# A change to a kernel

A Trainium2 kernel in raw Bass. Each change is traced through the code before it is run; then its result is given, and at the end why.

## The inputs

The reference program's inputs, by name, type and shape:

~~~text
x: float32 [3327, 128]
adj: float32 [3327, 3327]
L0_gnn_W: float32 [128, 128]
L0_gnn_b: float32 [128]
L1_gnn_Wq: float32 [1024, 128]
L1_gnn_Wk: float32 [1024, 128]
L1_gnn_Wv: float32 [1024, 128]
L1_gnn_Wo: float32 [128, 1024]
L2_gnn_W: float32 [128, 128]
L2_gnn_b: float32 [128]
L3_gnn_weight: float32 [128, 128]
L3_gnn_att_src: float32 [1, 128]
L3_gnn_att_dst: float32 [1, 128]
~~~

## The kernel

This version passes the check below. Parts that the changes do not touch are left out, as marked.

~~~python
from contextlib import ExitStack
import concourse.bass as bass
from concourse import mybir
F32 = mybir.dt.float32
F32R = mybir.dt.float32r
I32 = mybir.dt.int32
ALU = mybir.AluOpType
ACT = mybir.ActivationFunctionType
AX = mybir.AxisListType
P = 128
N = 3327
F = 128
BLOCKS = -(-N // P)
NP = BLOCKS * P
FULL = (BLOCKS - 1) * P
LAST = N - FULL
HALF = BLOCKS // 2
HEADS = 8
BATCHES = 128
QCOLS = HEADS * F
VG = HEADS + 1
SCALE = float(F) ** -0.5
EPS = 1e-5
BANK = 512
SPLITS = 2
PARTS = SPLITS * HEADS
# ... lines 27 to 32 stand in the diff
PART_BUFS = 3
NAT_BUFS = 4
TURN_BUFS = 3
EDGE_LOADS = 3
TILE_BUFS = 3
ACC_BUFS = 3
O_BUFS = 6
DEN_COLS = 6 * P
ACT_SCALES, ROOT_AFTER = 5, 4
LEAK = 0.2
CHUNKS = ((24, 2), (0, 8), (8, 8), (16, 8))
ACROSS = 8
WIDTH = ACROSS * P
SHARE = WIDTH // 4
DVE_SLOTS = 2
ADJ_SLOTS = BLOCKS + 2
PHASES = ((0, 6), (1, 64), (0, 5), (2, 64), (0, 5), (3, 64))
# ... lines 50 to 53 left out
HIGH, BOUND, ADJ_BOUND = 30.0, 40.0, 5.0
# ... lines 55 to 57 left out
ROUND = 1.0001
POOL_BLOCKS = (0, 3, 6, 9, 13, 16, 19, 22)
SETS = ((1, 2), (4, 5), (7, 8), (10, 11, 12), (14, 15), (17, 18), (20, 21), (23, 24, 25))
RING = 4
class Chain:
    def __init__(self, eng, sem):
        self.eng, self.sem, self.n = eng, sem, 0
# ... lines 65 to 68 left out
class Memory:
    def __init__(self, nc, stack):
        self.nc, self.stack, self.used = nc, stack, []
        stack.callback(self.clear)
    def clear(self):
        if self.used:
            self.nc.clear_and_free_semaphores(self.used)
            self.nc.all_engine_barrier()
    def sb(self, name, shape, dt=F32):
        return self.stack.enter_context(self.nc.sbuf_tensor(name, list(shape), dt))
    def sem(self, name):
        self.used.append(self.nc.alloc_semaphore(name))
        return self.used[-1]
    def sems(self, name, n):
        return [self.sem(f"{name}{k}") for k in range(n)]
# ... lines 84 to 93 left out
class RowNorm:
    def __init__(self, mem, name, group):
        self.group = group
        self.stats, self.moments = mem.sb(name + "_stats", [P, BLOCKS, 6]), mem.sb(name + "_moments", [P, BLOCKS, 2])
        self.var, self.rstd, self.tmp = (mem.sb(f"{name}_{x}", [P, BLOCKS]) for x in ("var", "rstd", "tmp"))
        self.var_ready, self.root_ready, self.normed = (mem.sem(f"{name}_{x}") for x in (
            "var_ready", "root_ready", "normed"))
# ... lines 101 to 104 left out
    def moments_of(self, nc, link, x, t):
# ... lines 106 to 113 left out
        v.tensor_scalar(self.columns(self.var, t), var, EPS, None, ALU.add).then_inc(self.var_ready, 1)
    def root(self, nc, act, t):
        act.wait_ge(self.var_ready, t + 1)
        nc.scalar.activation(self.columns(self.rstd, t), self.columns(self.var, t), ACT.Sqrt).then_inc(self.root_ready, 1)
    def scale(self, nc, dve, link, x, t):
# ... lines 119 to 124 left out
class Layer:
    def __init__(self, mem, name):
        self.w = mem.sb(name + "w", [P, F])
        self.z = mem.sb(name + "z", [P, BLOCKS, F])
        self.tile = [mem.sb(f"{name}tile{b}", [P, BLOCKS, P]) for b in range(TILE_BUFS)]
        self.w_loaded, self.loaded = mem.sem(name + "w_loaded"), mem.sems(name + "loaded", TILE_BUFS)
    def load(self, sp, adj_t, i, begin=0):
        b = i % TILE_BUFS
        sp.dma_start(self.tile[b][:, begin:BLOCKS, :].rearrange("p j q -> p (j q)"),
                     adj_t[i][:, begin:BLOCKS, :].rearrange("p j q -> p (j q)")).then_inc(self.loaded[b], LOAD)
class Projection:
    def __init__(self, mem):
        self.x_t = mem.sb("qkv_x_t", [P, NP])
        self.x_two = mem.sb("qkv_x_two", [P, BLOCKS // 2, 2, P])
        self.w_t = mem.sb("wqkv_t", [P, 3 * HEADS * P])
def adjacency_phase(nc, keep, x_in, w0, b0, b2, att_src, att_dst, adj, adj_t, factors, o_rows, layer, proj):
    regular = adj[0:FULL].rearrange("(i p) m -> i p m", p=P)
    flat_t = adj_t.rearrange("i p j q -> i p (j q)")
    with ExitStack() as stack:
        mem = Memory(nc, stack)
# ... lines 145 to 155 left out
        loaded = mem.sems("adj_loaded", NAT_BUFS)
        padded, last_zeroed = mem.sem("adj_padded"), mem.sem("adj_last_zeroed")
        summed, squared = mem.sem("adj_summed"), mem.sem("adj_squared")
        turned, copied = mem.sems("half_turned", 2), mem.sems("half_copied", 2)
        made = mem.sem("g0made")
        stored, kept = mem.sems("adj_stored", TURN_BUFS), mem.sems("g0kept", TURN_BUFS)
# ... lines 162 to 167 left out
        per = len(POOL_BLOCKS) // 2
        block = stack.enter_context(nc.Block())
        def bank(h):
            begin, end, at = halves[h]
# ... lines 172 to 177 left out
        def _(sp):
            def load(i):
                b = i % NAT_BUFS
                if i < BLOCKS - 1:
                    sp.dma_start(nat[b][:, 0:N], regular[i]).then_inc(loaded[b], LOAD)
                else:
                    sp.wait_ge(last_zeroed, 1)
                    sp.dma_start(nat[b][0:112, 0:N], adj[FULL:FULL + 112]).then_inc(loaded[b], LOAD)
                    sp.dma_start(nat[b][112:LAST, 0:N], adj[FULL + 112:N]).then_inc(loaded[b], LOAD)
# ... lines 187 to 228 left out
        def _(pe):
            def turn(s, h, of):
                begin, end, at = halves[h]
# ... lines 232 to 236 left out
            def project(s, h):
                begin, end, at = halves[h]
# ... lines 239 to 276 left out
        def _(act):
            for i in range(BLOCKS):
# ... lines 279 to 297 left out
                for h in range(2):
                    of = POOL_BLOCKS[per * h]
# ... lines 300 to 380 left out
def first_phase(nc, keep, adj_t, weights, layer, proj):
    x, z, deg = keep.x, layer.z, keep.deg0
    pairs, upper = BLOCKS // 2, BLOCKS - 1
    with ExitStack() as stack:
        mem = Memory(nc, stack)
# ... lines 386 to 389 left out
        acc_ready, done, rooted = (mem.sem("g0" + n) for n in ("acc_ready", "done", "rooted"))
# ... lines 391 to 399 left out
        def w_bank(n):
            at = BANK * (ACC_BUFS + 1 + n % w_banks)
# ... lines 402 to 410 left out
        def _(pe):
# ... lines 412 to 418 left out
            for i in range(BLOCKS):
# ... lines 420 to 429 left out
                if 0 <= n < w_sets:
# ... lines 431 to 433 left out
                    for k in range(BANK // P):
                        of, h = divmod(n * BANK // P + k, HEADS)
# ... lines 436 to 475 left out
def projection_phase(nc, keep, proj, parts_of, norms_of, v_ext):
    x_t, w_t = proj.x_t, proj.w_t.rearrange("p (n h c) -> p n h c", n=3, h=HEADS)
    with ExitStack() as stack:
        mem = Memory(nc, stack)
# ... lines 480 to 483 left out
        ones_set, padded = mem.sem("v_ones_set"), mem.sem("qkv_padded")
        projected, rounded, squared = mem.sem("qk_projected"), mem.sem("qk_rounded"), mem.sem("qk_squared")
        rested, normed = mem.sem("qk_rested"), mem.sem("qk_normed")
        stored = mem.sems("qk_stored", PART_BUFS)
# ... lines 488 to 490 left out
        rows = 2 * P
# ... lines 492 to 497 left out
        def part(b, s, odd):
            return parts[b][:, s, :, odd, :].bitcast(F32R)
        def v_bank(h, rows):
            at = BANK * (6 + h % 2)
# ... lines 502 to 508 left out
        def _(sp):
            for u in range(units):
                i, b = u // 2, u % PART_BUFS
                at = slice(rows * P * i, rows * P * (i + 1))
                sp.wait_ge(rested, 2 * u + 2)
                sp.dma_start(parts_of[u % 2][:, at].rearrange("a (r k) -> r a k", k=2 * P),
                             parts[b][:, :, :, :, :].rearrange("p s h o c -> p (s h) (o c)")).then_inc(stored[b], LOAD)
                sp.wait_ge(normed, 2 * u + 2)
                sp.dma_start(norms_of[u % 2][at].rearrange("(r k) -> r k", k=2 * P),
                             norm[b][:, :, :].rearrange("p o c -> p (o c)")).then_inc(stored[b], LOAD)
# ... lines 519 to 528 left out
            for b in range(PART_BUFS):
                sp.wait_ge(stored[b], len(range(b, units, PART_BUFS)) * 2 * LOAD)
# ... lines 531 to 533 left out
        def _(pe):
            pe.wait_ge(padded, 2)
            for u in range(units):
                for odd in range(2):
                    n = 2 * u + odd
                    if n >= 3:
                        pe.wait_ge(rested, n - 2)
# ... lines 541 to 554 left out
        def _(act):
            act.wait_ge(ones_set, 2)
            for u in range(units):
                b = u % PART_BUFS
                if u >= PART_BUFS:
                    act.wait_ge(stored[b], u // PART_BUFS * 2 * LOAD)
                for odd in range(2):
                    n = 2 * u + odd
                    act.wait_ge(projected, n + 1)
                    nc.scalar.activation(part(b, 0, odd), by_head(slot(n)), ACT.Copy).then_inc(rounded, 1)
                    if n >= 2:
                        act.wait_ge(normed, n - 1)
                    nc.scalar.activation(square[odd][:, :, :].rearrange("p h c -> p (h c)"), slot(n), ACT.Square
                                         ).then_inc(squared, 1)
# ... lines 569 to 578 left out
        def _(pool):
            for b in range(2):
                nc.gpsimd.memset(v_rows[b][:, :, HEADS:VG], 1.0).then_inc(ones_set, 1)
        @block.vector
        def _(dve):
            v = nc.vector
            v.memset(proj.x_two[:, units // 2 - 1, 1, P - 1:P], 0.0).then_inc(padded, 1)
            v.memset(x_t[:, N:NP], 0.0).then_inc(padded, 1)
            for u in range(units):
                b = u % PART_BUFS
                if u >= PART_BUFS:
                    dve.wait_ge(stored[b], u // PART_BUFS * 2 * LOAD)
                for odd in range(2):
                    n = 2 * u + odd
                    dve.wait_ge(rounded, n + 1)
                    dve.wait_ge(squared, n + 1)
                    v.tensor_tensor(part(b, 1, odd), by_head(slot(n)), part(b, 0, odd), ALU.subtract).then_inc(rested, 1)
                    v.reduce_sum(norm[b][:, odd, :], square[odd][:, :, :].rearrange("p h c -> p c h"), AX.X
                                 ).then_inc(normed, 1)
def by_batch(parts):
    return bass.AP(parts.tensor, 0, [[N, BATCHES], [GROUPS, PARTS], [1, NP]])
def load_k(sp, tile, row, k_d, sem):
    for a in range(SPLITS):
        sp.dma_start(tile[row + PARTS * a:row + PARTS * (a + 1), :], k_d).then_inc(sem, LOAD)
def load_q(sp, tile, row, n, q_d, sem):
    for a in range(KROWS // HEADS):
# ... lines 605 to 616 stand in the diff
        row_top = top.rearrange("p (i d) -> p i d", d=BATCHES)
        padded, loaded = mem.sem("max_padded"), mem.sems("max_loaded", 2)
        nat_loaded, nat_scaled = mem.sem("max_nat_loaded"), mem.sem("max_nat_scaled")
        scored, maxed = mem.sems("max_scored", 8), mem.sems("max_maxed", 8)
        topped, top_turned, top_copied = mem.sems("max_topped", 2), mem.sem("max_top_turned"), mem.sem("max_top_copied")
        ps = keep.ps
        pairs = BATCHES // 2
        blocks_of = [(j, min(4, 24 - j)) for j in range(0, 24, 4)] + [(24, 1), (25, 1)]
        block = stack.enter_context(nc.Block())
# ... lines 626 to 631 stand in the diff
                sp.dma_start(nat[0:112, 0:N], adj[bass.ds(i * P, 112)]).then_inc(nat_loaded, LOAD)
                sp.dma_start(nat[112:127, 0:N], adj[bass.ds(i * P + 112, 15)]).then_inc(nat_loaded, LOAD)
                last_row = nc.s_assert_within(i * P + (P - 1) - i // (BLOCKS - 1), P - 1, N - 1,
                                              skip_runtime_bounds_check_because="i // 25 is 1 for the last i alone")
                sp.dma_start(nat[127:P, 0:N], adj[bass.ds(last_row, 1)]).then_inc(nat_loaded, LOAD)
                with sp.Fori(0, pairs) as t:
                    for b in range(2):
                        d = 2 * t + b
                        sp.wait_ge(topped[b], i * pairs + t)
                        load_k(sp, k_tile[b], 0, k_of[d], loaded[b])
                        load_q(sp, q_tile[b], 0, P, q_of[d, :, bass.ds(i * P, P)], loaded[b])
        @block.tensor
        def _(pe):
            with pe.Fori(0, BLOCKS) as i:
                with pe.Fori(0, pairs) as t:
                    for b in range(2):
                        pe.wait_ge(loaded[b], (i * pairs + t + 1) * ((K_LOADS + Q_LOADS) * LOAD))
# ... lines 649 to 659 left out
        def _(pool):
            nc.gpsimd.memset(nat[:, N:NP], 0.0).then_inc(padded, 1)
        @block.scalar
        def _(act):
            act.wait_ge(padded, 1)
            with act.Fori(0, BLOCKS) as i:
                act.wait_ge(nat_loaded, (i + 1) * (3 * LOAD))
                nc.scalar.activation(nat[:, :], nat[:, :], ACT.Copy, scale=2.0 / SCALE).then_inc(nat_scaled, 1)
        @block.vector
        def _(dve):
            v = nc.vector
            with dve.Fori(0, BLOCKS) as i:
                with dve.Fori(0, pairs) as t:
                    for b in range(2):
# ... lines 674 to 678 left out
                        for s, (j, n) in enumerate(blocks_of):
                            cols = n * P if j < BLOCKS - 1 else LAST
# ... lines 681 to 688 left out
                            v.tensor_tensor_reduce(
                                out=junk[s % 2][:, 0:cols], in0=ps[:, BANK * s:BANK * s + cols],
                                in1=nat[:, P * j:P * j + cols], scale=1.0, scalar=-3.0e38, op0=ALU.add,
                                op1=ALU.max, accum_out=segs[b][:, s:s + 1]).then_inc(maxed[s], 1)
                        for s in range(8):
                            dve.wait_ge(maxed[s], ready)
                        v.reduce_max(row_top[:, bass.ds(i, 1), bass.ds(2 * t + b, 1)].rearrange("p a d -> p (a d)"),
                                     segs[b][:, :], AX.X).then_inc(topped[b], 1)
# ... lines 697 to 718 stand in the diff
            link = Chain(dve, chain)
# ... lines 720 to 732 stand in the diff
            link(v.tensor_tensor(small[:, 0:1], small[:, 0:1], small[:, 1:2], ALU.mult))
# ... lines 734 to 768 stand in the diff
    def __init__(self, mem, adj_t, factors):
        self.adj_t, self.factors = adj_t, factors
        self.tile = mem.sb("adj_ring", [P, ADJ_SLOTS * WIDTH])
        self.loaded = mem.sems("adj_ring_loaded", BLOCKS)
    def base(self, p):
        return AHEAD * (p // 2) % ADJ_SLOTS
    def slot(self, p, j):
        if many(PHASES[p][0]) > 1:
            return (self.base(p) - FEW_BACK + j // 4) % ADJ_SLOTS
        return (self.base(p) + j) % ADJ_SLOTS
    def block(self, p, j):
        width = CHUNKS[PHASES[p][0]][1] * P
        at = WIDTH * self.slot(p, j) + (width * (j % 4) if width < WIDTH else 0)
        return self.tile[:, at:at + width]
    def keys(self, p):
        starts = [WIDTH * ((self.base(p) - back) % ADJ_SLOTS) for back in KEYS_BACK]
        return [self.tile[:, at:at + NP] for at in starts]
    def load(self, sp, p, j, factored):
        first, nb = CHUNKS[PHASES[p][0]]
        of = self.adj_t[first:first + nb, :, j, :]
        if factored and j in POOL_BLOCKS:
            of = self.factors[first:first + nb, :, POOL_BLOCKS.index(j), :]
        sp.dma_start(self.block(p, j).rearrange("p (i q) -> p i q", q=P), of.rearrange("i p q -> p i q")
# ... lines 792 to 799 stand in the diff
    shift_of = q_shift.rearrange("s d n -> d s n")
    name = f"a{len(pool_blocks)}_"
    units = 2 * BLOCKS
    by_pool = [j in pool_blocks for j in range(BLOCKS)]
    n_pool = len(pool_blocks)
    n_dve = BLOCKS - n_pool
    pool_rank = [sum(by_pool[:j]) for j in range(BLOCKS)]
    dve_rank = [j - pool_rank[j] for j in range(BLOCKS)]
    rows_of = [P] * (BLOCKS - 1) + [LAST]
    if n_pool:
# ... lines 810 to 827 left out
    first_scored = min(range(BLOCKS), key=lambda j: (scored_at(j), j))
    last_phase = len(PHASES) - 1
    chunk_of = [c for c, _ in PHASES]
    pairs_before = [sum(n for _, n in PHASES[:p]) for p in range(len(PHASES) + 1)]
    first_of = [2 * sum(n for c, n in PHASES[:p] if c == chunk_of[p]) for p in range(len(PHASES))]
    per_load = (K_LOADS + Q_LOADS + 1) * LOAD
    def loads_of(p):
        several = many(chunk_of[p]) > 1
# ... lines 836 to 852 stand in the diff
            "added", "sums_exped", "scores_exped", "multiplied", "batch_summed"))
# ... lines 854 to 860 stand in the diff
        def score_place(j):
            return 2 * BANK * (DVE_SLOTS if by_pool[j] else dve_rank[j] % DVE_SLOTS)
        def score(j):
            return ps[:, score_place(j):score_place(j) + WIDTH]
        def sums_of(k):
            b, j = divmod(k, BLOCKS)
            return dve_probs[(b * n_sets + set_of[j]) % slots][:, 0:len(sets[set_of[j]]) * WIDTH]
        def probs(k):
            b, j = divmod(k, BLOCKS)
            if by_pool[j]:
                return pool_probs[(b * n_pool + pool_rank[j]) % pool_slots][:, :]
            n = sets[set_of[j]].index(j)
            return sums_of(k)[:, n * WIDTH:(n + 1) * WIDTH]
        def beside(p, flat):
            return flat.rearrange("p (g q) -> p g q", g=4) if many(chunk_of[p]) > 1 else flat
        def adj_of(p, j):
            block = ring.block(p, j)
            return block.unsqueeze(1).to_broadcast([P, 4, SHARE]) if many(chunk_of[p]) > 1 else block
        block = stack.enter_context(nc.Block())
# ... lines 880 to 902 stand in the diff
                return BATCHES - many(c) - many(c) * d
            def load_v(c, v_at, b):
                if many(c) == 1:
                    sp.dma_start(v_tile[b][:, 0, :, :].rearrange("p j h -> p (j h)"), v_of[v_at]).then_inc(v_loaded[b], LOAD)
                else:
                    sp.dma_start(v_tile[b][:, :, :, :].rearrange("p g j h -> p g (j h)"),
                                 v_of[bass.ds(v_at, 4)].rearrange("g p x -> p g x")).then_inc(v_loaded[b], LOAD)
            def used(p, js):
                done = 2 * pairs_before[p + 1] - 1
                for j in js:
                    if by_pool[j]:
                        sp.wait_ge(multiplied, done * n_pool + pool_rank[j] + 1)
                    else:
                        sp.wait_ge(added, done * n_dve + dve_rank[j] + 1)
            def all_scored(done):
                sp.wait_ge(scores_ready[False], done * n_dve)
                if n_pool:
                    sp.wait_ge(scores_ready[True], done * n_pool)
            def all_stored(g):
                if g:
                    sp.wait_ge(stored[1 - g % 2], (g // 2 + g % 2) * per_store)
            def store(p, ready, d, b):
                c = chunk_of[p]
                sp.wait_ge(acc_read, ready)
                for g in range(4):
                    batch, at = (d, CHUNKS[c][0] * P + SHARE * g) if many(c) == 1 else (4 * d + g, CHUNKS[c][0] * P)
                    sp.dma_start(o_of[batch, :, at:at + SHARE], o_tile[b][32 * g:32 * g + VG, :]).then_inc(stored[b], LOAD)
            def next_blocks(p, js):
                for j in js:
                    sp.wait_ge(ring.loaded[j], ring.ready(p, n_pool > 0))
                    ring.load(sp, p + 1, j, n_pool > 0)
            def values(p, u):
                load_v(chunk_of[p], v_of_unit(chunk_of[p], first_of[p] + u), u % 2)
# ... lines 936 to 943 left out
            def many_steady(p):
                begin = pairs_before[p]
                with sp.Fori(0, PHASES[p][1] - 1) as t:
                    for b in range(2):
# ... lines 948 to 952 left out
                        sp.wait_ge(stored[1 - b], stores)
# ... lines 954 to 991 left out
            def next_of_few(p, j):
                sp.wait_ge(ring.loaded[j], ring.ready(p, n_pool > 0))
                ring.load(sp, p + 1, j, n_pool > 0)
            def to_many(p):
# ... lines 996 to 1006 left out
                values(p + 1, 0)
                store(p, done, d - 2, 0)
                for k in range(2, FEW_SLOTS):
                    used(p, range(4 * k, min(4 * k + 4, BLOCKS)))
                    next_blocks(p, (AHEAD + k,))
                all_stored(done - 1)
                all_scored(done)
                load(p + 1, 1, 1)
                next_blocks(p, range(keys_from + KEYS_SLOTS, BLOCKS))
# ... lines 1016 to 1024 stand in the diff
                    ring.load(sp, 0, j, False)
                    sp.wait_ge(ring.loaded[j], ring.ready(0, False))
            for p in range(last_phase):
                if many(chunk_of[p]) > 1:
                    few_steady(p)
                    to_many(p)
                else:
                    many_steady(p)
# ... lines 1033 to 1035 left out
            for n in (2, 1):
                all_stored(done - n)
                store(last_phase, done - n + 2, 2 * PHASES[last_phase][1] - n, n % 2)
            for b in range(2):
                sp.wait_ge(stored[b], pairs_before[-1] * per_store)
        @block.tensor
        def _(pe):
            def scores(k, p, unit, pair, begun):
                of, j = divmod(k, BLOCKS)
                b = of % 2
# ... lines 1046 to 1052 stand in the diff
                elif begun or of or dve_rank[j] >= DVE_SLOTS:
                    pe.wait_ge(added, (unit + of) * n_dve + (dve_rank[j] + 1 - DVE_SLOTS))
# ... lines 1055 to 1061 stand in the diff
                                               q_tile[b][row:row + SCORE_ROWS, half * n:half * (n + 1)].bitcast(F32R),
                                               start=True, stop=True)
                ins.then_inc(scores_ready[by_pool[j]], 1)
            def weigh(k, p, unit, pair):
                of, j = divmod(k, BLOCKS)
                b = of % 2
                several = many(chunk_of[p]) > 1
                if by_pool[j]:
                    pe.wait_ge(multiplied, (unit + of) * n_pool + (pool_rank[j] + 1))
                else:
                    pe.wait_ge(sums_exped, (unit + of) * n_sets + (set_of[j] + 1))
                if j == first_weighed:
                    pe.wait_ge(v_loaded[b], (pair + of // 2 + 1) * LOAD)
                    pe.wait_ge(acc_read, unit + of)
# ... lines 1076 to 1109 left out
        def _(act):
            nc.scalar.activation(warm[:, :], keep.ones[:, :], ACT.Exp)
            with act.Fori(0, pairs_before[-1]) as pair:
                for k in range(units):
                    b, j = divmod(k, BLOCKS)
                    unit = pair * 2 + b
                    if by_pool[j]:
                        act.wait_ge(scores_ready[True], unit * n_pool + (pool_rank[j] + 1))
                        nc.scalar.activation(probs(k), score(j), ACT.Exp, scale=SCALE).then_inc(scores_exped, 1)
                    elif j == sets[set_of[j]][-1]:
                        act.wait_ge(added, unit * n_dve + (dve_rank[j] + 1))
                        nc.scalar.activation(sums_of(k), sums_of(k), ACT.Exp, scale=2.0).then_inc(sums_exped, 1)
        @block.gpsimd
        def _(pool):
            def multiply(p, pair, first):
                for k in range(units):
                    b, j = divmod(k, BLOCKS)
                    if by_pool[j]:
                        if first and b == 0:
                            pool.wait_ge(ring.loaded[j], ring.ready(p, True))
                        pool.wait_ge(scores_exped, (pair * 2 + b) * n_pool + (pool_rank[j] + 1))
                        nc.gpsimd.tensor_tensor(beside(p, probs(k)), beside(p, probs(k)), adj_of(p, j),
                                                ALU.mult).then_inc(multiplied, 1)
# ... lines 1133 to 1139 left out
        def _(dve):
# ... lines 1141 to 1144 left out
            def add(p, pair, first):
                for k in range(units):
                    b, j = divmod(k, BLOCKS)
                    unit = pair * 2 + b
                    if not by_pool[j]:
                        if first and b == 0:
                            dve.wait_ge(ring.loaded[j], ring.ready(p, n_pool > 0))
                        dve.wait_ge(scores_ready[False], unit * n_dve + (dve_rank[j] + 1))
                        v.scalar_tensor_tensor(
                            out=beside(p, probs(k)), in0=beside(p, score(j)), scalar=SCALE / 2, in1=adj_of(p, j),
                            op0=ALU.mult, op1=ALU.add).then_inc(added, 1)
                    if j == FINISH_AT:
                        finish(1 - b, unit)
            v.memset(ps[:, BANK * 6:], 1.0).then_inc(cleared, 1)
# ... lines 1159 to 1164 left out
            dve.wait_ge(stored[1], (pairs_before[-1] - 1) * per_store)
            finish(1, 2 * pairs_before[-1])
class Edge:
    def __init__(self, mem):
        self.w, self.w_t = mem.sb("e_w", [P, F]), mem.sb("e_w_t", [P, F])
        self.att, self.by_dst = mem.sb("e_att", [P, P]), mem.sb("e_by_dst", [P, P])
        self.h = mem.sb("e_h", [P, BLOCKS, F])
        self.dst = mem.sb("e_dst", [P, NP])
        self.src = mem.sb("e_src", [P, BLOCKS])
        self.nat = [mem.sb(f"e_nat{b}", [P, NP]) for b in range(EDGE_LOADS)]
        self.w_loaded, self.loaded = mem.sem("e_w_loaded"), mem.sems("e_loaded", EDGE_LOADS)
    def load(self, sp, adj, i):
        b = i % EDGE_LOADS
        if i < BLOCKS - 1:
            sp.dma_start(self.nat[b][:, 0:N], adj[P * i:P * (i + 1)]).then_inc(self.loaded[b], LOAD)
        else:
            sp.dma_start(self.nat[b][0:112, 0:N], adj[FULL:FULL + 112]).then_inc(self.loaded[b], LOAD)
            sp.dma_start(self.nat[b][112:LAST, 0:N], adj[FULL + 112:N]).then_inc(self.loaded[b], LOAD)
def output_phase(nc, keep, wo, o_rows, adj_t, w2, second):
    x = keep.x
    rows = o_rows.rearrange("h (i r c) -> i r h c", r=P, c=P)
    pairs = BLOCKS // 2
    with ExitStack() as stack:
        mem = Memory(nc, stack)
# ... lines 1189 to 1196 left out
        loaded = mem.sems("o_loaded", O_BUFS)
# ... lines 1198 to 1218 left out
        def _(pe):
# ... lines 1220 to 1241 left out
            for t in range(pairs):
                for i in (2 * t, 2 * t + 1):
# ... lines 1244 to 1246 left out
                    for h in range(HEADS):
                        at = QCOLS * (i % 2) + P * h
                        ins = nc.tensor.transpose(ps[:, at:at + P], o[i % O_BUFS][:, h, :], keep.ident[:, :])
                    ins.then_inc(turned, 1)
                for i in (2 * t, 2 * t + 1):
# ... lines 1252 to 1254 left out
                    at = BANK * (4 + i % 2)
# ... lines 1256 to 1285 left out
        def _(dve):
            v = nc.vector
            link = Chain(dve, chain)
            def divide(i):
                row = o[i % O_BUFS]
# ... lines 1291 to 1303 left out
            for t in range(pairs):
# ... lines 1305 to 1307 left out
                for i in (2 * t, 2 * t + 1):
                    dve.wait_ge(projected, i + 1)
                    at = BANK * (4 + i % 2)
# ... lines 1311 to 1322 left out
        mem = Memory(nc, stack)
# ... lines 1324 to 1445 left out
def edge_phase(nc, keep, adj, out, edge):
    x, h, dst, src, nat = keep.x, edge.h, edge.dst, edge.src, edge.nat
    with ExitStack() as stack:
        mem = Memory(nc, stack)
# ... lines 1450 to 1473 left out
        half = 4 * BANK
# ... lines 1475 to 1492 left out
        def _(pe):
            pe.wait_ge(padded, EDGE_LOADS + 2)
            for i in range(BLOCKS):
                rows, begin, end = rows_of[i], i == 0, i == BLOCKS - 1
# ... lines 1497 to 1524 left out
        def _(act):
            a = nc.scalar
            act.wait_ge(src_ready, 1)
            for i in range(BLOCKS):
# ... lines 1529 to 1532 left out
                a.activation(edges[i % 2][:, :], edges[i % 2][:, :], ACT.Exp, bias=low_src[:, i:i + 1],
                             scale=1.0 - LEAK).then_inc(exped, 1)
            act.wait_ge(weighed, BLOCKS)
            a.activation(z_t[:, 0:half], ps[:, 0:half], ACT.Copy).then_inc(z_copied, 1)
            for t in range(2):
                norm.root(nc, act, t)
                act.wait_ge(shift_ready, t + 1)
                for i in by_act[t]:
                    ins = a.activation(x[:, i, :], x[:, i, :], ACT.Identity, bias=shift[:, i:i + 1],
                                       scale=norm.rstd[:, i:i + 1])
                ins.then_inc(act_scaled, 1)
        @block.gpsimd
        def _(pool):
            for b in range(EDGE_LOADS):
                nc.gpsimd.memset(nat[b][:, N:NP], 1.0).then_inc(padded, 1)
# ... lines 1548 to 1550 left out
        def _(dve):
            v = nc.vector
            link = Chain(dve, chain)
            v.tensor_scalar(low_src[:, :], src[:, :], LEAK, None, ALU.mult).then_inc(src_ready, 1)
            dve.wait_ge(padded, EDGE_LOADS + 2)
            loads = [0] * EDGE_LOADS
            for i in range(BLOCKS):
                b, rows = i % 2, rows_of[i]
# ... lines 1559 to 1561 left out
                dve.wait_ge(edge.loaded[i % EDGE_LOADS], loads[i % EDGE_LOADS])
                if i >= 2:
                    dve.wait_ge(summed, i - 1)
                v.tensor_tensor(tau[b][0:rows, :], edges[b][0:rows, :], nat_i[0:rows, :], ALU.mult).then_inc(tau_ready, 1)
# ... lines 1566 to 1568 left out
                v.tensor_tensor(both[b][0:rows, :], tau[b][0:rows, :], nat_i[0:rows, :], ALU.mult).then_inc(both_ready, 1)
# ... lines 1570 to 1575 left out
            v.tensor_copy(den_rows[:, :], ps[:, NP:8 * BANK]).then_inc(den_copied, 1)
            v.tensor_copy(z_t[:, half:NP], ps[:, half:NP]).then_inc(z_copied, 1)
# ... lines 1578 to 1580 left out
            v.reciprocal(den[:, 4 * DEN_COLS // P:BLOCKS], ps[:, NP + 1:NP + 1 + rest // P]).then_inc(den_read, 1)
            dve.wait_ge(den_read, 2)
            def join(i):
                dve.wait_ge(z_turned, min((i // 4 + 1) * 4, BLOCKS))
                v.scalar_tensor_tensor(out=x[:, i, :], in0=ps[:, P * i:P * (i + 1)], scalar=den[:, i:i + 1],
                                       in1=x[:, i, :], op0=ALU.mult, op1=ALU.add).then_inc(joined, 1)
# ... lines 1587 to 1610 left out
class Kept:
    def __init__(self, mem):
        self.ps = mem.stack.enter_context(mem.nc.psum_tensor("ps", [P, 8 * BANK], F32))
        self.x = mem.sb("x", [P, BLOCKS, F])
        self.ident = mem.sb("ident", [P, P])
        self.ones = mem.sb("ones", [P, 1])
        self.bias0, self.bias2 = mem.sb("bias0", [P, F]), mem.sb("bias2", [P, F])
        self.att_src, self.att_dst = mem.sb("att_src", [P, F]), mem.sb("att_dst", [P, 1])
        self.rowsum, self.squares = mem.sb("rowsum", [P, BLOCKS]), mem.sb("squares", [P, BLOCKS])
        self.deg0, self.deg2 = mem.sb("deg0", [P, BLOCKS]), mem.sb("deg2", [P, BLOCKS])
def program(nc, x, adj, w0, b0, wq, wk, wv, wo, w2, b2, w3, att_src, att_dst, out):
# ... lines 1622 to 1624 left out
    q_parts, k_parts = scratch("q_parts", (PARTS, GROUPS)), scratch("k_parts", (PARTS, GROUPS))
    q_norms, k_norms = scratch("q_norms", (GROUPS,)), scratch("k_norms", (GROUPS,))
    q_shift = scratch("q_shift", (SPLITS, BATCHES, NP))
    factors = scratch("factors", (BLOCKS, P, len(POOL_BLOCKS), P))
    v_ext, o_rows = scratch("v_ext", (2 * P, VROWS, VG)), scratch("o_rows", (VG, GROUPS))
    with ExitStack() as stack:
        keep = Kept(Memory(nc, stack))
        with ExitStack() as begin:
            proj = Projection(Memory(nc, begin))
            with ExitStack() as layer:
                first = Layer(Memory(nc, layer), "g0")
                adjacency_phase(nc, keep, x, w0, b0, b2, att_src, att_dst, adj, adj_t, factors, o_rows, first, proj)
                first_phase(nc, keep, adj_t, (wq, wk, wv), first, proj)
            projection_phase(nc, keep, proj, (q_parts, k_parts), (q_norms, k_norms), v_ext)
# ... lines 1639 to 1658 stand in the diff
                second = Layer(Memory(nc, layer), "g2")
                output_phase(nc, keep, wo, o_rows, adj_t, w2, second)
                second_phase(nc, keep, adj_t, adj, w3, second, edge)
            edge_phase(nc, keep, adj, out, edge)
INPUTS = ("x", "adj", "L0_gnn_W", "L0_gnn_b", "L1_gnn_Wq", "L1_gnn_Wk", "L1_gnn_Wv", "L1_gnn_Wo", "L2_gnn_W",
          "L2_gnn_b", "L3_gnn_weight", "L3_gnn_att_src", "L3_gnn_att_dst")
def kernel(**inputs):
    import numpy as np
    import concourse.bacc as bacc
# ... lines 1668 to 1678 left out
~~~

## The check

Each version is built for the chip and then run in the instruction-level simulator with its race detector on. The run must end, and the outputs must be finite and agree with the reference within bounds. A version can fail by a data race, a semaphore race, a deadlock, NaN or inf, wrong values, a read of memory that it has not written, or a refusal by the build. The simulator fills memory that was never written with NaN and refuses most reads of bytes that still belong to an earlier tile.

## Change 1, to the kernel above

~~~diff
--- before.py
+++ after.py
@@ -27,6 +27,8 @@
 KROWS = SPLITS * PARTS
 SCORE_ROWS = KROWS + SPLITS
 LOWER = P // 2
+HALVES_OF_ROWS = ((LOWER, 512), (0, 0))
+FIRST_BLOCKS = 6
 GROUPS = NP * P
 VROWS = NP + 2
 LOAD = 16
@@ -605,12 +607,38 @@
         s = a // SPLITS
         sp.dma_start(tile[row + HEADS * a:row + HEADS * (a + 1), 0:n], q_d[HEADS * s:HEADS * (s + 1)]).then_inc(sem, LOAD)
 K_LOADS, Q_LOADS = SPLITS, KROWS // HEADS
-def row_max_phase(nc, keep, adj, k_parts, q_parts, top, k_rows):
+class Rows:
+    def __init__(self, mem, k_parts, q_parts):
+        self.k_of, self.q_of = by_batch(k_parts), by_batch(q_parts)
+        self.k = [mem.sb(f"a_k{b}", [P, NP]) for b in range(2)]
+        self.q = [mem.sb(f"a_q{b}", [P, WIDTH // 2]) for b in range(2)]
+        self.loaded = [mem.sems(f"a_loaded{b}_", 2) for b in range(2)]
+        self.shift_stored = mem.sem("a_shift_stored")
+    def given(self, ring, p, d, b, tiles):
+        c = PHASES[p][0]
+        at, half = CHUNKS[c][0] * P, WIDTH // 2
+        for (row, bank), sem in zip(HALVES_OF_ROWS, self.loaded[b]):
+            if many(c) == 1:
+                first = at + (half if bank else 0)
+                yield row, sem, d, self.k[b], self.q[b][:, :], slice(first, first + half)
+            else:
+                for n in tiles:
+                    yield (row, sem, 4 * d + (2 if bank else 0) + n, (self.k[b], ring.keys(p)[b])[n],
+                           self.q[b][:, SHARE * n:SHARE * (n + 1)], slice(at, at + SHARE))
+    def load(self, sp, ring, p, d, b, tiles=(0, 1)):
+        for row, sem, batch, k_to, q_to, cols in self.given(ring, p, d, b, tiles):
+            load_k(sp, k_to, row, self.k_of[batch], sem)
+            load_q(sp, q_to, row, cols.stop - cols.start, self.q_of[batch, :, cols], sem)
+    def load_shift(self, sp, ring, shift_of, p, d, b, tiles=(0, 1)):
+        for row, sem, batch, _, q_to, cols in self.given(ring, p, d, b, tiles):
+            sp.dma_start(q_to[row + KROWS:row + SCORE_ROWS, 0:cols.stop - cols.start], shift_of[batch, :, cols]
+                         ).then_inc(sem, LOAD)
+def row_max_phase(nc, keep, adj, k_parts, q_parts, top, rows):
     k_of, q_of = by_batch(k_parts), by_batch(q_parts)
     with ExitStack() as stack:
         mem = Memory(nc, stack)
         nat = mem.sb("max_nat", [P, NP])
-        k_tile = [k_rows[b][0:KROWS, :] for b in range(2)]
+        k_tile = [rows.k[b][0:KROWS, :] for b in range(2)]
         q_tile = [mem.sb(f"max_q{b}", [KROWS, P]) for b in range(2)]
         junk = [mem.sb(f"max_junk{b}", [P, BANK]) for b in range(2)]
         segs = [mem.sb(f"max_segs{b}", [P, 8]) for b in range(2)]
@@ -626,6 +654,8 @@
         @block.sync
         def _(sp):
             sp.wait_ge(padded, 1)
+            for sem in rows.loaded[0]:
+                sp.wait_ge(sem, 2 * (K_LOADS + Q_LOADS) * LOAD)
             with sp.Fori(0, BLOCKS) as i:
                 for b in range(2):
                     sp.wait_ge(topped[b], i * pairs)
@@ -697,22 +727,32 @@
             dve.wait_ge(top_turned, 1)
             v.tensor_copy(top[:, 0:N], ps[:, 0:N]).then_inc(top_copied, 1)
             v.memset(top[:, N:NP], 0.0)
-def bound_phase(nc, keep, q_norms, k_norms, top, flag, ring, k_tile):
+def shift_parts(ring):
+    return [ring.tile[:, 4 * WIDTH * n:4 * WIDTH * n + NP] for n in range(SPLITS)]
+def bound_phase(nc, keep, q_norms, k_norms, flag, ring, rows, q_shift):
+    part = shift_parts(ring)
     with ExitStack() as stack:
         mem = Memory(nc, stack)
-        q_len, k_len = mem.sb("b_q_len", [P, N]), mem.sb("b_k_len", [P, N])
-        k_top, small = mem.sb("b_k_top", [P, 1]), mem.sb("b_small", [P, 2])
+        q_len, k_len, top = mem.sb("b_q_len", [P, N]), mem.sb("b_k_len", [P, N]), mem.sb("b_top", [P, NP])
+        k_top, q_top, small = mem.sb("b_k_top", [P, 1]), mem.sb("b_q_top", [P, 1]), mem.sb("b_small", [P, 2])
         most, all_most = mem.sb("b_most", [P, 2]), mem.sb("b_all_most", [P, 2])
-        k_loaded, q_loaded = mem.sem("b_k_loaded"), mem.sem("b_q_loaded")
-        squared, rooted = mem.sem("b_squared"), mem.sem("b_rooted")
+        k_loaded, q_loaded, ones_set = mem.sem("b_k_loaded"), mem.sem("b_q_loaded"), mem.sem("b_ones_set")
+        k_topped, q_topped, rooted = mem.sem("b_k_topped"), mem.sem("b_q_topped"), mem.sem("b_rooted")
+        rounded, rested = mem.sem("b_rounded"), mem.sem("b_rested")
         mosts, most_known, chain = mem.sem("b_mosts"), mem.sem("b_most_known"), mem.sem("b_chain")
         block = stack.enter_context(nc.Block())
         @block.sync
         def _(sp):
             sp.dma_start(k_len[:, :], k_norms[0:BATCHES * N].rearrange("(d n) -> d n", n=N)).then_inc(k_loaded, LOAD)
             sp.dma_start(q_len[:, :], q_norms[0:BATCHES * N].rearrange("(d n) -> d n", n=N)).then_inc(q_loaded, LOAD)
-            for j in range(BLOCKS):
+            sp.wait_ge(ones_set, 2)
+            rows.load(sp, ring, 0, 0, 0)
+            for j in range(FIRST_BLOCKS):
                 ring.load(sp, 0, j, True)
+            sp.wait_ge(rounded, 1)
+            sp.dma_start(q_shift[0], part[0]).then_inc(rows.shift_stored, LOAD)
+            sp.wait_ge(rested, 1)
+            sp.dma_start(q_shift[1], part[1]).then_inc(rows.shift_stored, LOAD)
         @block.vector
         def _(dve):
             v = nc.vector
@@ -720,13 +760,15 @@
             v.memset(top[:, N:NP], 0.0)
             v.reduce_max(most[:, 1:2], keep.squares[:, :], AX.X).then_inc(mosts, 1)
             dve.wait_ge(k_loaded, LOAD)
-            link(v.reduce_max(k_top[:, :], k_len[:, :], AX.X))
+            v.reduce_max(k_top[:, :], k_len[:, :], AX.X).then_inc(k_topped, 1)
             dve.wait_ge(q_loaded, LOAD)
-            v.tensor_scalar(q_len[:, :], q_len[:, :], k_top[:, 0:1], None, ALU.mult).then_inc(squared, 1)
+            v.reduce_max(q_top[:, :], q_len[:, :], AX.X).then_inc(q_topped, 1)
             dve.wait_ge(rooted, 1)
-            v.reduce_max(most[:, 0:1], q_len[:, :], AX.X).then_inc(mosts, 1)
-            link(v.tensor_scalar(top[:, 0:N], q_len[:, :], ROUND, HIGH / SCALE, ALU.mult, ALU.subtract))
-            link(v.tensor_scalar(top[:, 0:N], top[:, 0:N], 0.0, None, ALU.max))
+            link(v.tensor_scalar(top[:, 0:N], k_len[:, :], -ROUND, HIGH / SCALE, ALU.mult, ALU.add))
+            v.tensor_scalar(part[0].bitcast(F32R), top[:, :], 0.0, None, ALU.min).then_inc(rounded, 1)
+            dve.wait_ge(rounded, 1)
+            v.scalar_tensor_tensor(out=part[1].bitcast(F32R), in0=top[:, :], scalar=0.0,
+                                   in1=part[0].bitcast(F32R), op0=ALU.min, op1=ALU.subtract).then_inc(rested, 1)
             dve.wait_ge(most_known, 1)
             link(v.tensor_scalar(small[:, 0:1], all_most[:, 0:1], BOUND / (SCALE * ROUND), None, ALU.is_le))
             link(v.tensor_scalar(small[:, 1:2], all_most[:, 1:2], ADJ_BOUND * ADJ_BOUND, None, ALU.is_le))
@@ -734,35 +776,39 @@
             link(v.tensor_copy(flag[:, :], small[:, 0:1]))
         @block.scalar
         def _(act):
-            act.wait_ge(squared, 1)
-            nc.scalar.activation(q_len[:, :], q_len[:, :], ACT.Sqrt).then_inc(rooted, 1)
+            act.wait_ge(k_topped, 1)
+            act.wait_ge(q_loaded, LOAD)
+            nc.scalar.activation(k_len[:, :], q_len[:, :], ACT.Sqrt, scale=k_top[:, 0:1]).then_inc(rooted, 1)
+            act.wait_ge(q_topped, 1)
+            nc.scalar.activation(most[:, 0:1], q_top[:, :], ACT.Sqrt, scale=k_top[:, 0:1]).then_inc(mosts, 1)
         @block.gpsimd
         def _(pool):
             for b in range(2):
-                nc.gpsimd.memset(k_tile[b][:, :], 1.0)
-                nc.gpsimd.memset(ring.keys(0)[b], 1.0)
+                nc.gpsimd.memset(rows.k[b][:, :], 1.0).then_inc(ones_set, 1)
+                nc.gpsimd.memset(ring.keys(0)[b], 1.0).then_inc(ones_set, 1)
             pool.wait_ge(mosts, 2)
             nc.gpsimd.partition_all_reduce(all_most[:, :], most[:, :], P, bass.bass_isa.ReduceOp.max).then_inc(most_known, 1)
-def shift_phase(nc, keep, top, q_shift):
+def shift_phase(nc, keep, top, q_shift, ring, rows):
+    part = shift_parts(ring)
     with ExitStack() as stack:
         mem = Memory(nc, stack)
-        part = [mem.sb(f"s_part{s}", [P, NP]) for s in range(SPLITS)]
-        rounded, rested, stored = mem.sem("s_rounded"), mem.sem("s_rested"), mem.sem("s_stored")
+        rounded, rested = mem.sem("s_rounded"), mem.sem("s_rested")
         block = stack.enter_context(nc.Block())
         @block.sync
         def _(sp):
             sp.wait_ge(rounded, 1)
-            sp.dma_start(q_shift[0], part[0][:, :]).then_inc(stored, LOAD)
+            sp.dma_start(q_shift[0], part[0]).then_inc(rows.shift_stored, LOAD)
             sp.wait_ge(rested, 1)
-            sp.dma_start(q_shift[1], part[1][:, :]).then_inc(stored, LOAD)
-            sp.wait_ge(stored, SPLITS * LOAD)
+            sp.dma_start(q_shift[1], part[1]).then_inc(rows.shift_stored, LOAD)
+            sp.wait_ge(rows.shift_stored, 2 * SPLITS * LOAD)
         @block.vector
         def _(dve):
             v = nc.vector
-            v.tensor_scalar(part[0][:, :].bitcast(F32R), top[:, :], -1.0, None, ALU.mult).then_inc(rounded, 1)
+            dve.wait_ge(rows.shift_stored, SPLITS * LOAD)
+            v.tensor_scalar(part[0].bitcast(F32R), top[:, :], -1.0, None, ALU.mult).then_inc(rounded, 1)
             dve.wait_ge(rounded, 1)
-            v.scalar_tensor_tensor(out=part[1][:, :].bitcast(F32R), in0=top[:, :], scalar=-1.0,
-                                   in1=part[0][:, :].bitcast(F32R), op0=ALU.mult, op1=ALU.subtract).then_inc(rested, 1)
+            v.scalar_tensor_tensor(out=part[1].bitcast(F32R), in0=top[:, :], scalar=-1.0,
+                                   in1=part[0].bitcast(F32R), op0=ALU.mult, op1=ALU.subtract).then_inc(rested, 1)
 def many(c):
     return ACROSS // CHUNKS[c][1]
 class AdjRing:
@@ -792,8 +838,8 @@
                      ).then_inc(self.loaded[j], LOAD)
     def ready(self, p, factored):
         return (p + 1 if factored else p + 2) * LOAD
-def attention_phase(nc, keep, ring, k_tile, pool_blocks, k_parts, q_parts, q_shift, v_ext, o_rows):
-    k_of, q_of = by_batch(k_parts), by_batch(q_parts)
+def attention_phase(nc, keep, ring, rows, pool_blocks, q_shift, v_ext, o_rows):
+    k_tile, q_tile, loaded = rows.k, rows.q, rows.loaded
     v_of = bass.AP(v_ext.tensor, VROWS * VG + (BATCHES - 1) * BLOCKS * VG,
                    [[(VROWS - BLOCKS) * VG, BATCHES], [VROWS * VG, P], [1, VG * BLOCKS]])
     o_of = bass.AP(o_rows.tensor, 0, [[N, BATCHES], [GROUPS, VG], [1, NP]])
@@ -836,17 +882,16 @@
         return per_load * (1 + several), LOAD if several and p else 0
     loads_before = [sum(n * loads_of(k)[0] + loads_of(k)[1] for k, (_, n) in enumerate(PHASES[:p]))
                     for p in range(len(PHASES))]
-    def loads_to(p, pair):
+    twice = 0 if n_pool else 2 * (K_LOADS + Q_LOADS) * LOAD
+    def loads_to(p, pair, b):
         per, extra = loads_of(p)
-        return (pair - pairs_before[p] + 1) * per + (loads_before[p] + extra)
+        return (pair - pairs_before[p] + 1) * per + (loads_before[p] + extra + (0 if b else twice))
     with ExitStack() as stack:
         mem = Memory(nc, stack)
-        q_tile = [mem.sb(f"{name}q{b}", [P, WIDTH // 2]) for b in range(2)]
         v_tile = [mem.sb(f"{name}v{b}", [P, 4, BLOCKS, VG]) for b in range(2)]
         dve_probs = [mem.sb(f"{name}probs{n}", [P, set_size[n] * WIDTH]) for n in range(slots)]
         pool_probs = [mem.sb(f"{name}pool_probs{b}", [P, WIDTH]) for b in range(pool_slots)]
         o_tile = [mem.sb(f"{name}o{b}", [P, SHARE]) for b in range(2)]
-        loaded = [mem.sems(f"{name}loaded{b}_", 2) for b in range(2)]
         v_loaded, cleared = mem.sems(name + "v_loaded", 2), mem.sem(name + "cleared")
         scores_ready = mem.sems(name + "scores_ready", 2)
         added, sums_exped, scores_exped, multiplied, batch_summed = (mem.sem(name + x) for x in (
@@ -854,7 +899,6 @@
         warm = mem.sb(name + "warm", [P, 1])
         acc_read, stored = mem.sem(name + "acc_read"), mem.sems(name + "stored", 2)
         ps = keep.ps
-        halves_of_rows = ((LOWER, BANK), (0, 0))
         keys = [[(k_tile[b], ring.keys(p)[b]) for b in range(2)] for p in range(len(PHASES))]
         per_store = 4 * LOAD
         acc = [ps[:, BANK * (6 + b):BANK * (6 + b) + SHARE] for b in range(2)]
@@ -880,23 +924,10 @@
         @block.sync
         def _(sp):
             def load(p, d, b, tiles=(0, 1)):
-                c = chunk_of[p]
-                at, half = CHUNKS[c][0] * P, WIDTH // 2
-                for (row, bank), sem in zip(halves_of_rows, loaded[b]):
-                    if many(c) == 1:
-                        first = at + (half if bank else 0)
-                        given = [(d, k_tile[b], q_tile[b][:, :], slice(first, first + half))]
-                    else:
-                        given = [(4 * d + (2 if bank else 0) + n, keys[p][b][n], q_tile[b][:, SHARE * n:SHARE * (n + 1)],
-                                  slice(at, at + SHARE)) for n in tiles]
-                    for batch, k_to, q_to, cols in given:
-                        width = cols.stop - cols.start
-                        load_k(sp, k_to, row, k_of[batch], sem)
-                        load_q(sp, q_to, row, width, q_of[batch, :, cols], sem)
-                        sp.dma_start(q_to[row + KROWS:row + SCORE_ROWS, 0:width], shift_of[batch, :, cols]
-                                     ).then_inc(sem, LOAD)
+                rows.load(sp, ring, p, d, b, tiles)
+                rows.load_shift(sp, ring, shift_of, p, d, b, tiles)
             def set_ones(p, b):
-                for (row, bank), sem in zip(halves_of_rows, loaded[b]):
+                for (row, bank), sem in zip(HALVES_OF_ROWS, loaded[b]):
                     at = slice(row + KROWS, row + SCORE_ROWS)
                     sp.dma_start(keys[p][b][1][at, :], k_tile[b][at, :]).then_inc(sem, LOAD)
             def v_of_unit(c, d):
@@ -1016,9 +1047,15 @@
                 sp.wait_ge(batch_summed, done)
                 values(p + 1, 1)
                 store(p, done + 1, d - 1, 1)
-            for b in range(2):
-                load(0, b, b)
-                values(0, b)
+            sp.wait_ge(rows.shift_stored, (1 if n_pool else 2) * SPLITS * LOAD)
+            if not n_pool:
+                rows.load(sp, ring, 0, 0, 0)
+            rows.load_shift(sp, ring, shift_of, 0, 0, 0)
+            values(0, 0)
+            for j in range(FIRST_BLOCKS, BLOCKS):
+                ring.load(sp, 0, j, True)
+            load(0, 1, 1)
+            values(0, 1)
             for j in range(BLOCKS):
                 sp.wait_ge(ring.loaded[j], ring.ready(0, True))
                 if not n_pool:
@@ -1046,7 +1083,7 @@
                 several = many(chunk_of[p]) > 1
                 if j == first_scored:
                     for sem in loaded[b]:
-                        pe.wait_ge(sem, loads_to(p, pair + of // 2))
+                        pe.wait_ge(sem, loads_to(p, pair + of // 2, b))
                 if by_pool[j]:
                     if begun or of or pool_rank[j]:
                         pe.wait_ge(scores_exped, (unit + of) * n_pool + pool_rank[j])
@@ -1055,7 +1092,7 @@
                 place = score_place(j)
                 half = SHARE if several else WIDTH // 2
                 for n in range(1 + several):
-                    for row, bank in halves_of_rows:
+                    for row, bank in HALVES_OF_ROWS:
                         at = place + bank + half * n
                         ins = nc.tensor.matmul(ps[:, at:at + half],
                                                keys[p][b][n][row:row + SCORE_ROWS, P * j:P * (j + 1)].bitcast(F32R),
@@ -1639,20 +1676,21 @@
         with ExitStack() as heads:
             mem = Memory(nc, heads)
             ring = AdjRing(mem, adj_t, factors)
-            k_tile = [mem.sb(f"a_k{b}", [P, NP]) for b in range(2)]
+            rows = Rows(mem, k_parts, q_parts)
             with ExitStack() as bound_stack:
                 mem = Memory(nc, bound_stack)
-                top = mem.sb("top", [P, NP])
                 flag = mem.sb("flag", [P, 1], mybir.dt.int32)
-                bound_phase(nc, keep, q_norms, k_norms, top, flag, ring, k_tile)
+                bound_phase(nc, keep, q_norms, k_norms, flag, ring, rows, q_shift)
                 bounded = nc.values_load(flag[0:1, 0:1], min_val=0, max_val=1)
-                with nc.If(bounded < 1):
-                    row_max_phase(nc, keep, adj, k_parts, q_parts, top, k_tile)
-                shift_phase(nc, keep, top, q_shift)
             with nc.If(bounded < 1):
-                attention_phase(nc, keep, ring, k_tile, (), k_parts, q_parts, q_shift, v_ext, o_rows)
+                with ExitStack() as again:
+                    mem = Memory(nc, again)
+                    top = mem.sb("top", [P, NP])
+                    row_max_phase(nc, keep, adj, k_parts, q_parts, top, rows)
+                    shift_phase(nc, keep, top, q_shift, ring, rows)
+                attention_phase(nc, keep, ring, rows, (), q_shift, v_ext, o_rows)
             with nc.Else():
-                attention_phase(nc, keep, ring, k_tile, POOL_BLOCKS, k_parts, q_parts, q_shift, v_ext, o_rows)
+                attention_phase(nc, keep, ring, rows, POOL_BLOCKS, q_shift, v_ext, o_rows)
         with ExitStack() as tail:
             edge = Edge(Memory(nc, tail))
             with ExitStack() as layer:
~~~

### Trace

1. The hunks, in order.
- Constants: `HALVES_OF_ROWS = ((64, 512), (0, 0))`, `FIRST_BLOCKS = 6`.
- New class `Rows`: owns `k[0..1]` [128, 3328], `q[0..1]` [128, 512], `loaded[b][0..1]`, `shift_stored`; `load` and `load_shift` split the old loader.
- `row_max_phase`: takes `rows.k`; SP waits on `rows.loaded[0]`.
- `bound_phase`: `top` is local; new `shift_parts` inside `ring.tile`; new `ones_set`, `k_topped`, `q_topped`, `rounded`, `rested`; SP issues `rows.load(sp, ring, 0, 0, 0)`, six ring blocks and two stores of `q_shift`; the Sqrt writes `k_len`; the four Pool memsets increment `ones_set`.
- `shift_phase`: parts in the ring, `rows.shift_stored` in place of `stored`.
- `attention_phase`: shared `q_tile` and `loaded`; `twice`; `loads_to(p, pair, b)`; a new SP opening that loads ring blocks 6 to 25.
- `program`: row maximum and shift move under `nc.If(bounded < 1)`.

2. Numbers. `PARTS` = 16, `KROWS` = 32, `SCORE_ROWS` = 34, `K_LOADS` = 2, `Q_LOADS` = 4, `WIDTH` = 1024, `SHARE` = 256, `ADJ_SLOTS` = 28. `PHASES[0]` is chunk 0, `CHUNKS[0] = (24, 2)`, so `many(0)` = 8 // 2 = 4.

3. What `rows.load(sp, ring, 0, 0, 0)` writes. With `many(c)` = 4, `given` takes the else branch with d = 0, b = 0, `tiles=(0, 1)`:
- row 64, n = 0: batch 2 into `self.k[0]`; n = 1: batch 3 into `ring.keys(0)[0]`.
- row 0, n = 0: batch 0 into `self.k[0]`; n = 1: batch 1 into `ring.keys(0)[0]`.
`load_k` writes partitions row to row + 31, all 3328 columns, in two DMAs. So the early load writes both `rows.k[0]` and `ring.keys(0)[0]`. Each semaphore of `loaded[0]` gains 2 × 6 × 16 = 192.

4. The memsets that cover those bytes. The Pool loop issues:
- b = 0: `memset(rows.k[0])`, `ones_set` to 1; `memset(ring.keys(0)[0])`, to 2.
- b = 1: `memset(rows.k[1])`, to 3; `memset(ring.keys(0)[1])`, to 4.
SP runs `sp.wait_ge(ones_set, 2)` before the load. Does the value 2 mean the two b = 0 memsets, or only some two of four? The Trainium skill, "TensorE: Matmul & The Clock Gate", states that GPSIMD is strict FIFO per Q7 core. The Trainium skill, "GPSIMD Engine Reference", states that an instruction completes only when all eight cores have their writes landed, and warns that a core may start the next instruction while another core still works on the previous one. That warning concerns cross-partition reads, not completion order: each core takes the memsets in order and each completion needs all eight cores, so memset 3 cannot complete before memset 2. The value 2 names exactly the two buffers of step 3.

5. The two later memsets still in flight. `rows.k[1]` is a separate tensor and is first loaded in the attention block or `row_max_phase`, after the barrier in `Memory.clear`. `ring.keys(0)[1]` lies in `ring.tile`, which SP and DVE now write without waiting for `ones_set` to reach 4. Does it overlap `keys(0)[0]`, the six early blocks or the parts? With `base(0)` = 0:
- blocks 0 to 3 share slot `-FEW_BACK % 28`, blocks 4 and 5 the next slot, at 256 columns each;
- keys start at slot `-back % 28` and span 3328 columns, 3.25 slots;
- `part[0]` is columns 0 to 3327, `part[1]` columns 4096 to 7423, slots 0 to 7.
The passing code loaded all 26 blocks of phase 0 in this same block with no wait on these memsets, and without a race, so blocks and keys are disjoint by address. The two key areas are live together in phase 0. Keys and blocks are counted backwards from slot 28, the parts forwards from 0. `FEW_BACK`, `KEYS_BACK` and `AHEAD` are in lines left out, so the exact slots cannot be formed; 8 key slots plus 7 block slots counted back from 28 would fill 13 to 27, clear of 0 to 7.

6. `bound_phase`, ACT and DVE. The Sqrt overwrites `k_len`; its last reader is `reduce_max(k_top, k_len)`, closed by `act.wait_ge(k_topped, 1)`, which also covers the `k_top` scale. `q_len` is now only read, by both engines after `q_loaded`. `most[:, 0:1]` is written by ACT after `q_topped`, `most[:, 1:2]` by DVE, and Pool waits `mosts` ≥ 2 from exactly two increments. DVE reads `k_len` after `rooted`. `top[:, N:NP]` is zeroed by the early DVE memset, which has no increment; the read of `top[:, :]` follows `link(...)` on a later DVE instruction. The body of `Chain` is left out; a wait on a later instruction of that in-order queue covers the memset. `dve.wait_ge(rounded, 1)` orders the read of `part[0]`.

7. Values. Old: top = max(ROUND·len − H, 0), part0 = −top. New: top = H − ROUND·len, part0 = min(top, 0), the same number; part1 = min(top, 0) − part0 is the rounding rest. Padding column gives min(0, 0) = 0. The row maximum sqrt(q_top·k_top) equals the maximum of sqrt(q_len·k_top), as the root is monotone; squared norms are not negative.

8. DMAs that outlive `bound_phase`. The loads and both `q_shift` stores have no wait inside the block. Their SBUF ends (`rows.k`, `rows.q`, `ring.tile`) and semaphores belong to the `heads` memory, which stays alive, so no freed tile is touched. `k_len` and `q_len` loads are waited. The attention opening waits `shift_stored` ≥ 32 before `load_shift` reads `q_shift` and before any later ring load could land on slots 0 to 7.

9. Counts, bounded branch (`n_pool` = 8, `twice` = 0). `per_load` = 7 × 16 = 112, per pair 224 in phase 0. `loaded[0][*]`: 192 early plus 2 × 16 from `load_shift` = 224 = `loads_to(0, 0, 0)`. `loaded[1][*]`: `load(0, 1, 1)` gives 224. Pair 5 waits 6 × 224 = 1344, as before. All increments up to each level are needed to reach it, since later loads follow `all_scored`. `ring.loaded[j]` gains 16 once, early for j < 6 and in the opening for j = 6 to 25, and `ring.ready(0, True)` = 16.

10. Counts, other branch. `row_max_phase` waits 192 on both semaphores before it overwrites `rows.k[0]`. `shift_phase` DVE waits `shift_stored` ≥ 32 before rewriting the parts; SP ends at 64, and attention waits 64. `loaded[0]`: 192 + 192 + 32 = 416 = 224 + `twice`. The reload of `q[0]` and `keys(0)[0]` follows the 192 wait. Ring blocks go 16, then 32 after the unfactored load.

11. Space and operands. In `bound_phase` the two 2 KiB `q` tiles are added, `top` only moves. Row maximum and shift lose `top` of the bound stack or the two parts; attention holds the same `q` bytes. `min` is a plain ALU operation on SBUF operands, and a [P, 1] pointer `scale` is legal for ACT. The rows of ones at partitions 32, 33, 96, 97 come from the memsets and `load_k` does not touch them.

12. Weighing. No printed line shows a fault that is certain. The riskiest new access is the early DMA into `ring.keys(0)[0]`, closed by `sp.wait_ge(ones_set, 2)`. Residual risks are the placement of the parts against the unseen ring constants and a wait at 2 on a semaphore that climbs to 4. The forecast is a pass.

Verdict before the run: it passes the check (chance of passing: 70 in 100).

### Result

The version failed with a data race.

~~~text
RaceCondition: Single-core race (core 0)
WRITE(a8_v0) without proper synchronization with prior op READ(flag) which is Activation_sequencer instruction #472, but this WRITE is only synchronized with Activation_sequencer instructions through #470. The current op is SDMA packets on HWDGE queue of SP (qSPDynamicHW) engines 0,1,2,3,4,5,6,7,8,9,10,11,12,13,14,15 (#219 on engine 0).
Prior Instruction I-4981 : ACT TensorLoad out=[R[Activation_tmp_load_flag_4979]] in=[dt.int32@flag_set:[[1, 1], [1, 1]]] 
Current Instruction I-19828 :  SP DMACopy out=[dt.float32@a8_v0_set:[[936, 128], [234, 4], [1, 234]]] in=[dt.float32@v_ext_set+3746952:[[29970, 128], [29736, 4], [1, 234]]] queue=qSPDynamicHW mode=Copy oob_is_err=True cce_op=AluOpType.bypass single_packet=False ant_dge_precooked=True  update:S[a8_v_loaded0]+=16
~~~

## Trying a fix

The message sets the write of `a8_v0` by an SP DMA (I-19828) against ACT's load of `flag` into a register (I-4981). That load is ACT sequencer instruction #472; the DMA is ordered only after #470. `flag` belongs to `bound_stack`, whose `Memory` holds no semaphore, so `clear` issues no barrier when the stack closes. Before the change, `shift_phase` stood after `values_load` inside that stack, and its own `Memory.clear` brought the barrier. The change moves it under `nc.If(bounded < 1)`, so `values(0, 0)` may fill bytes freed from `flag` while ACT still reads them. `row_max_phase` is exposed likewise. A repair must order all engines' reads before any reuse; one barrier after `values_load` serves both branches and keeps no bytes. The `again` stack needs none: `shift_phase` ends with one.

~~~diff
--- before.py
+++ after.py
@@ -1683,4 +1683,5 @@
                 bound_phase(nc, keep, q_norms, k_norms, flag, ring, rows, q_shift)
                 bounded = nc.values_load(flag[0:1, 0:1], min_val=0, max_val=1)
+                nc.all_engine_barrier()
             with nc.If(bounded < 1):
                 with ExitStack() as again:
~~~

The barrier follows the register loads on every engine, so SP cannot issue the load of `a8_v0` until ACT has passed #472. It is the call that `Memory.clear` already makes, and it does not wait for the early DMAs, whose tiles and semaphores live in `heads`. No count or space total changes. The remaining risk is a second fault later in attention, in the shared `loaded` counts or the ring; the printed arithmetic shows none, so passing is likely. Chance of passing: 86 in 100.

The patched version passed the check.

The run confirms that the barrier after `values_load` ends the race; the patched version was not run on a chip. It cures the fault and keeps the change, but the engines now meet before the branch; DMAs already issued run on. "`row_max_phase` is exposed likewise" is not shown: the message names `a8_v0` alone, and there `top`, allocated first and first written by DVE only after the eight `maxed` waits, likely takes the freed bytes.

## Why change 1 failed

The bytes of a freed tile may be written again only once every engine's access to that tile is ordered before the write. The code gives the rule: `Memory.clear` runs `all_engine_barrier()` only `if self.used`. Before the change the semaphores of `shift_phase` forced that barrier. The Trainium skill, "Trainium Architecture — The Big Picture", calls unsynchronised access to one memory a real hazard: on a chip a late ACT load would read `v_ext` bits as the branch flag.

The trace in hindsight. No step visited `flag`. Step 1 reduced the last hunk to "row maximum and shift move under `nc.If(bounded < 1)`" and listed neither `flag` nor the barrier that left with `shift_phase`. Step 8's "no freed tile is touched" is true of the DMAs that outlive `bound_phase`, the only accesses it checked; no step asked whether the closing of `bound_stack` still brings a barrier. The printed `if self.used:` showed that it does not, and step 12's "No printed line shows a fault that is certain" misses this.

Step 11 is false for `row_max_phase`: it keeps `top`, now in the `again` stack, and gains the two 2 KiB `q` tiles. The counts of steps 2, 3, 9 and 10 (192, 224, 1344, 416) recount correctly. Both residual risks of step 12, the placement of the parts and `sp.wait_ge(ones_set, 2)`, stand unchanged in the patched version, so neither failed the check.

To carry over. When a phase is moved out of a memory scope, check what the scope's last instruction now is and whether a barrier or a wait still orders it before the next write of the freed bytes; here a scope without semaphores frees its tiles with no barrier. A register load such as `values_load` counts as a read of the tile and must be ordered before the next tile's first write.
